# A change to a kernel

A Trainium2 kernel in raw Bass. Each change is traced through the code before it is run; then its result is given, and at the end why.

## The inputs

From the reference program:

~~~python
kernel_name = 'mk_gps_d1_gnn_r32_7830a0'
~~~

The reference program's inputs, by name, type and shape:

~~~text
x: float32 [3125, 256]
src: int32 [53125]
dst: int32 [53125]
edge_type_64: int32 [53125]
L0_gnn_query_emb: float32 [256]
L0_gnn_Wq: float32 [256, 256]
L0_gnn_bq: float32 [256]
L0_gnn_Wk: float32 [256, 256]
L0_gnn_bk: float32 [256]
L0_gnn_Wv: float32 [256, 256]
L0_gnn_bv: float32 [256]
L0_gnn_rel_w: float32 [64, 64]
L0_gnn_Wo: float32 [256, 256]
L0_gnn_bo: float32 [256]
L0_gnn_gamma: float32 [256]
L0_gnn_beta: float32 [256]
L0_mix_Wq: float32 [256, 256]
L0_mix_Wkv: float32 [512, 256]
L0_mix_Wproj: float32 [256, 256]
L0_mix_bproj: float32 [256]
L0_ffn_gate_w: float32 [256, 8]
L0_ffn_gate_b: float32 [8]
L0_ffn_W1: float32 [8, 256, 512]
L0_ffn_b1: float32 [8, 512]
L0_ffn_W2: float32 [8, 512, 256]
L0_ffn_b2: float32 [8, 256]
~~~

## The kernel

This version passes the check below. Parts that the changes do not touch are left out, as marked.

~~~python
from contextlib import ExitStack
# ... lines 2 to 7 stand in the diff
AX = mybir.AxisListType
P = 128
N = 3125
C = 256
NT = (N + P - 1) // P
E_REAL = 53125
ET = (E_REAL + P - 1) // P
H, D = 4, 64
NREL = 64
MD = 32
NS = ET + NT - 1
SC = 4
SP_ = NS // SC
G = 4
NG = NS // G
UN = 10
RG = 5
BIG = 1.0e30
EPS = 1.0e-5
# ... lines 27 to 29 left out
class Seq:
    def __init__(self, eng, sem, base=0, per=None):
        self.eng, self.sem, self.base, self.n, self.per = eng, sem, base, 0, per
    def __call__(self, ins):
        ins.then_inc(self.sem, 1)
        self.n += 1
        self.eng.wait_ge(self.sem, self.base + self.n)
    def close(self):
        assert self.per is None or self.n == self.per, (self.n, self.per)
def wait(eng, sem, count):
# ... lines 40 to 59 stand in the diff
            sp.dma_start(WQM[:, :, :], d["m_WqT"].rearrange("(k p) n -> p k n", p=P)).then_inc(s_ld, 16)
            for j, n in enumerate(("g_bq", "g_bk", "g_bv")):
# ... lines 62 to 77 stand in the diff
            v.memset(T["onesr"][:, :], 1.0).then_inc(s_one, 1)
            v.memset(T["zero"][:, :], 0.0).then_inc(s_one, 1)
            v.wait_ge(s_id, 3)
            q(v.tensor_copy(T["iota_f"][:, :], T["iota_i"][:, :]))
            q(v.tensor_copy(T["iota_p"][:, :], T["iota_pi"][:, :]))
# ... lines 83 to 149 stand in the diff
            pe.wait_ge(s_ld, 160)
# ... lines 151 to 182 stand in the diff
def phase_steps(nc, sem, T, d):
    s_ld, s_v, s_io, s_pe, s_cp, s_g, s_st, s_rdy, s_tr, s_ev = (sem("st_" + n) for n in
        ("loads", "vector", "iota", "products", "copied", "gathered", "stored", "ready", "transposed", "evac"))
    EI, rows, DL = T["EI"], T["rows"], T["DL"]
    with nc.Block() as block:
        @block.sync
        def _(sp):
# ... lines 190 to 197 stand in the diff
            pool.iota(T["t_i"][0:1, :], [[1, ET]], base=0, channel_multiplier=0).then_inc(s_io, 1)
            pool.iota(T["s_i"][:, :], [[SP_, SC]], base=0, channel_multiplier=1).then_inc(s_io, 1)
            pool.wait_ge(s_cp, 1)
            for c in range(SC):
                pool.indirect_dma_start(EI[0:SP_, c, :], None, d["edges"], bass.IndirectOffsetOnAxis(ap=T["tI"][0:SP_, c:c + 1], axis=0)).then_inc(s_g, 16)
        @block.vector
        def _(v):
            q = Seq(v, s_v)
            v.wait_ge(s_ld, 16)
# ... lines 207 to 210 left out
            q(v.tensor_copy(T["st"][0:1, :], T["t_i"][0:1, :]))
            v.tensor_tensor(T["st"][0:1, 1:ET], T["st"][0:1, 1:ET], T["hi"][0:1, 0:ET - 1], ALU.add).then_inc(s_rdy, 1)
            q(v.tensor_copy(T["s_f"][:, :], T["s_i"][:, :]))
            v.wait_ge(s_pe, 1)
            for c in range(SC):
                q(v.tensor_scalar(T["junk"][:, :], T["ps_a"][:, 0:ET], T["s_f"][:, c:c + 1], None, ALU.is_le, ALU.add,
                                  accum_out=T["cnt"][:, c:c + 1]))
            q(v.tensor_scalar(T["cnt"][:, :], T["cnt"][:, :], -1.0, None, ALU.add))
            q(v.tensor_tensor(T["bS"][:, :], T["s_f"][:, :], T["cnt"][:, :], ALU.subtract))
# ... lines 220 to 226 stand in the diff
                q(v.tensor_copy(DL[0:R, c, :], EI[0:R, c, 0:P]))
                q(v.tensor_scalar(DL[0:R, c, :], DL[0:R, c, :], T["b128"][0:R, c:c + 1], -1.0, ALU.subtract, ALU.max))
                q(v.tensor_scalar(DL[0:R, c, :], DL[0:R, c, :], float(P), None, ALU.min))
                q(v.tensor_scalar(T["valid"][0:R, c, :], DL[0:R, c, :], 0.0, None, ALU.is_ge))
                q(v.tensor_scalar(T["junk"][0:R, 0:P], DL[0:R, c, :], float(P), None, ALU.is_lt))
                q(v.tensor_tensor(T["valid"][0:R, c, :], T["valid"][0:R, c, :], T["junk"][0:R, 0:P], ALU.mult))
                for nb, pen in ((1, "penf"), (2, "penb")):
                    q(v.tensor_tensor(T[pen][0:R, c, :], EI[0:R, c, 0:P], EI[0:R, c, nb * P:(nb + 1) * P], ALU.not_equal))
                    q(v.tensor_tensor(T[pen][0:R, c, :], T[pen][0:R, c, :], T["valid"][0:R, c, :], ALU.mult))
# ... lines 236 to 242 stand in the diff
            q(v.tensor_copy(T["DC"][:, :], T["ps_b"][:, 0:NS]))
        @block.tensor
        def _(pe):
            pe.wait_ge(s_rdy, 1)
            pe.matmul(T["ps_a"][:, 0:ET], T["onesr"][0:1, :], T["st"][0:1, :], start=True, stop=True).then_inc(s_pe, 1)
            pe.wait_ge(s_v, 12)
            for c in range(SC):
                m = pe.transpose(T["ps_a"][0:1, c * SP_:(c + 1) * SP_], T["bS"][0:SP_, c:c + 1], T["ident"][0:SP_, 0:SP_])
# ... lines 251 to 264 left out
def feed_indices(a, T, ixs, s_ix, s_used):
    def group(j, u):
        g = UN * j + u
        wait(a, s_used, g - RG + 1)
        a.copy(ixs[:, u % RG, :], T["SRC"][:, bass.ds(g * G, G)]).then_inc(s_ix, 1)
    each_group(a, group)
def gather_rows(pool, table, ixs, rows, s_ix, s_g):
    def group(j, u):
        pool.wait_ge(s_ix, UN * j + u + 1)
        pool.nop(nofuse=True)
        for k in range(G):
            c0 = ((u % RG) * G + k) * C
            pool.indirect_dma_start(rows[:, c0:c0 + C], None, table,
                                    bass.IndirectOffsetOnAxis(ap=ixs[:, u % RG, k:k + 1], axis=0)).then_inc(s_g[u % RG][k], 16)
# ... lines 279 to 281 left out
def phase_scores(nc, sem, T, d):
    s_bc = [sem(f"sc_rows{h}") for h in range(2)]
    s_g = [[sem(f"sc_gathered{h}{k}") for k in range(G)] for h in range(RG)]
    s_ix, s_oh, s_q, s_ku, s_pr, s_done, s_ld, s_rel = (sem("sc_" + n) for n in
        ("indices", "onehots", "products", "modified", "multiplied", "reduced", "loads", "relations"))
    with nc.Block() as block:
        @block.sync
        def _(sp):
            sp.dma_start(T["rel"][:, :], d["g_rel_w"]).then_inc(s_ld, 16)
            def group(j, u):
                g, h = UN * j + u, u % 2
                wait(sp, s_oh, 2 * g - 2)
                sp.dma_start(T["dlb"][:, h, :], d["dl_rows"][bass.ds(g * G, G), :].rearrange("s e -> (s e)").unsqueeze(0).broadcast_to([P, G * P])).then_inc(s_bc[h], 16)
                sp.dma_start(T["tyb"][:, h, :], d["ty_rows"][bass.ds(g * G, G), :].rearrange("s e -> (s e)").unsqueeze(0).broadcast_to([NREL, G * P])).then_inc(s_bc[h], 16)
            each_group(sp, group)
        @block.scalar
        def _(a):
            feed_indices(a, T, T["ixs"], s_ix, s_ku)
        @block.gpsimd
        def _(pool):
# ... lines 302 to 352 stand in the diff
    R, B = SP_, SC * H
    ST, SX, F, penL, LR, E4, CR = (T[n] for n in ("ST", "SX", "F", "penL", "LR", "E4", "CR"))
    S4 = T["S"][:, :].rearrange("p (c s h) -> p c h s", c=SC, h=H)
    def flat(t):
        return t[0:R, :, :].rearrange("p b e -> p (b e)")
    def by_head(pen):
        return pen[0:R, :, :].unsqueeze(2).broadcast_to([R, SC, H, P])
    with nc.Block() as block:
        @block.tensor
        def _(pe):
# ... lines 363 to 366 left out
            for w in range(2):
# ... lines 368 to 371 left out
                m.then_inc(s_e, 1)
# ... lines 373 to 376 left out
            pe.wait_ge(s_x, 1)
# ... lines 378 to 382 left out
        def _(a):
            a.wait_ge(s_in, 1)
            a.activation(ST[0:R, :, :], ST[0:R, :, :], ACT.Exp).then_inc(s_x, 1)
        @block.vector
        def _(v):
# ... lines 388 to 392 left out
            def direction(w, src, out, pen, edge, end, order):
# ... lines 394 to 398 left out
                v.tensor_copy(LR[0:R, 1, :].rearrange("p (c h) -> p c h", h=H),
                              T["rp"][0:R, :].unsqueeze(2).broadcast_to([R, SC, H])).then_inc(s_lr, 1)
                v.wait_ge(s_e, w + 1)
                q(v.tensor_copy(T["E2"][0:H, :, :], T["ps_e"][0:H, :, 0:NS]))
                if w == 0:
                    q(v.tensor_tensor_scan(E4[0:H, :], T["E2"][0:H, 1, :], T["E2"][0:H, 0, :], -BIG, ALU.add, ALU.max))
                    q(v.memset(CR[0:H, 0:1], -BIG))
                    v.tensor_copy(CR[0:H, 1:NS], E4[0:H, 0:NS - 1]).then_inc(s_c, 1)
                else:
                    q(v.tensor_tensor_scan(E4[0:H, ::-1], T["E2"][0:H, 1, ::-1], T["E2"][0:H, 0, ::-1], -BIG, ALU.add, ALU.max))
                    q(v.memset(CR[0:H, NS - 1:NS], -BIG))
                    v.tensor_copy(CR[0:H, 0:NS - 1], E4[0:H, 1:NS]).then_inc(s_c, 1)
# ... lines 411 to 417 left out
            v.tensor_tensor(flat(ST), flat(ST), flat(SX), ALU.subtract).then_inc(s_in, 1)
# ... lines 419 to 421 left out
def phase_aggregate(nc, sem, T, d):
    s_g = [[sem(f"ag_gathered{h}{k}") for k in range(G)] for h in range(RG)]
    s_ix, s_oh, s_w, s_o, s_acc = (sem("ag_" + n) for n in ("indices", "onehots", "weighted", "products", "added"))
    A = C + H
    with nc.Block() as block:
# ... lines 427 to 433 left out
        def _(pe):
            def group(j, u):
                g, h = UN * j + u, u % 2
                pe.wait_ge(s_oh, (g + 1) * G)
                pe.wait_ge(s_w, g + 1)
                wait(pe, s_acc, (g - 1) * G + 1)
                for k in range(G):
# ... lines 441 to 443 left out
                    pe.matmul(o[:, C:A], lhs, T["S"][:, bass.ds((g * G + k) * H, H)], start=True, stop=True).then_inc(s_o, 1)
            each_group(pe, group)
        @block.vector
        def _(v):
            v.memset(T["ACC"][:, :], 0.0).then_inc(s_acc, 1)
            def weigh(j, u):
                g, h = UN * j + u, u % 2
                wait(v, s_o, (g - 1) * G)
                for k in range(G):
                    v.tensor_scalar(T["PM"][:, h, k, :], T["iota_f"][:, :], T["DC"][:, bass.ds(g * G + k, 1)], None, ALU.is_equal).then_inc(s_oh, 1)
                for k in range(G):
                    v.wait_ge(s_g[u % RG][k], landed(j, u))
                v.tensor_tensor(T["WV"][:, h, :].rearrange("p (x d) -> p x d", d=D),
                                T["VG"][:, (u % RG) * G * C:(u % RG + 1) * G * C].rearrange("p (x d) -> p x d", d=D),
# ... lines 458 to 468 stand in the diff
                weigh(0, u)
                add(0, u - 1)
            with v.Fori(1, NG // UN, 1) as j:
                weigh(j, 0)
                add(j - 1, UN - 1)
                for u in range(1, UN):
                    weigh(j, u)
                    add(j, u - 1)
            add(NG // UN - 1, UN - 1)
def phase_combine(nc, sem, T, d):
    s_ld, s_w, s_vt, s_i, s_v, s_c, s_pe, s_ct, s_m, s_a, s_t, s_tc, s_y, s_q, s_sq, s_g, s_xf, s_nd, s_ra, s_gl = (sem("cb_" + n) for n in
        ("loads", "weights", "v_rows", "iota", "vector", "context", "context_turned", "context_copied", "mix_matrix", "scalar",
         "turned", "turned_copied", "rows", "mixed", "variance", "gates", "normed", "denominators", "reciprocals", "logits"))
    A = C + H
    X, rstd, nmr, QT, ACC, Y = (T[n] for n in ("X", "rstd", "nmr", "QT", "ACC", "Y"))
    CH = [(n0, min(512, NT * P - n0)) for n0 in range(0, NT * P, 512)]
    with nc.Block() as block:
        @block.sync
        def _(sp):
            sp.dma_start(T["Wo"][:, :, :], d["g_Wo"].rearrange("(k p) n -> p k n", p=P)).then_inc(s_ld, 16)
            sp.dma_start(T["WP"][:, :, :], d["m_WprojT"].rearrange("(k p) n -> p k n", p=P)).then_inc(s_ld, 16)
            sp.dma_start(T["GW"][:, :, :], d["f_gate_w"].rearrange("(k p) n -> p k n", p=P)).then_inc(s_ld, 16)
            for j, n in enumerate(("g_bo", "m_bproj")):
                sp.dma_start(T["brow2"][0:1, j * C:(j + 1) * C], d[n].rearrange("(a n) -> a n", a=1)).then_inc(s_ld, 16)
            sp.dma_start(T["gbrow"][0:1, :], d["f_gate_b"].rearrange("(a n) -> a n", a=1)).then_inc(s_ld, 16)
            for n in ("gamma", "beta"):
                sp.dma_start(T[n][:, :], d["g_" + n].rearrange("(a n) -> a n", a=1).broadcast_to([P, C])).then_inc(s_ld, 16)
            def rows(i):
                wait(sp, s_vt, i)
                sp.dma_start(T["Vt"][:, :], d["vtab"][bass.ds(i * P, P), :]).then_inc(s_w, 16)
# ... lines 499 to 502 left out
        def _(pool):
            pool.iota(T["bd_o"][:, :], [[0, P]], base=0, channel_multiplier=1).then_inc(s_i, 1)
            pool.iota(T["rank_i"][:, :], [[-1, NEXP]], base=NEXP, channel_multiplier=0).then_inc(s_i, 1)
            pool.iota(T["bd_e"][:, :], [[1, P]], base=0, channel_multiplier=0).then_inc(s_i, 1)
        @block.vector
        def _(v):
# ... lines 509 to 514 left out
            for a in range(2):
                q(v.tensor_scalar(T["KS"][:, a, :], T["BD"][:, :], T["CTX"][:, a, P:P + 1], None, ALU.mult))
                v.tensor_tensor(T["CB"][:, a, :], T["CTX"][:, a, 0:P], T["BD"][:, :], ALU.mult).then_inc(s_c, 1)
# ... lines 518 to 521 left out
            for j, (a, n0, w) in enumerate([(a, n0, w) for a in range(2) for n0, w in CH]):
                v.wait_ge(s_nd, j + 1)
                wait(v, s_ra, j)
                q(v.tensor_scalar(T["dv"][:, 0:w], T["ps_d"][:, j % 2, 0:w], 1e-6, None, ALU.max))
                q(v.reciprocal(T["dv"][:, 0:w], T["dv"][:, 0:w]))
                v.tensor_tensor(QT[:, a, n0:n0 + w], QT[:, a, n0:n0 + w], T["dv"][:, 0:w], ALU.mult).then_inc(s_ra, 1)
            n0 = q.n
# ... lines 529 to 534 left out
            def head(i):
                q = Seq(v, s_v, i * 11 + n0, 11)
                acc = ACC[:, bass.ds(i * A, A)]
# ... lines 538 to 545 left out
                v.tensor_tensor(m3, m3, T["dn"][:, :].unsqueeze(2).broadcast_to([P, H, D]), ALU.mult).then_inc(s_vt, 1)
# ... lines 547 to 552 left out
                v.tensor_tensor(x, x, T["ps_y"][:, C:2 * C], ALU.add).then_inc(s_q, 1)
# ... lines 554 to 558 left out
            def inverse_deviation(k):
                mv = T["mv2"][:, :].rearrange("p (t a) -> p t a", a=2)
                v.tensor_scalar(rstd[:, :], mv[:, :, 1], EPS, None, ALU.add).then_inc(s_sq, 1)
                v.wait_ge(s_a, k)
# ... lines 563 to 582 left out
            def last(i):
                v.wait_ge(s_t, i + NT)
                v.tensor_scalar(T["xn2"][:, :], X[:, bass.ds(i, 1), :].rearrange("p a c -> p (a c)"), rstd[:, bass.ds(i, 1)], nmr[:, bass.ds(i, 1)],
                                ALU.mult, ALU.add).then_inc(s_xf, 1)
# ... lines 587 to 634 left out
        def _(pe):
# ... lines 636 to 648 left out
            def head(i):
                pe.wait_ge(s_vt, i + 1)
                pe.transpose(T["ps_t2"][:, 0, :], T["msg"][:, 0:P], T["ident"][:, :])
                pe.transpose(T["ps_t2"][:, 1, :], T["msg"][:, P:C], T["ident"][:, :]).then_inc(s_t, 1)
                pe.wait_ge(s_tc, 2 * i + 2)
                wait(pe, s_q, i)
# ... lines 655 to 659 left out
                pe.matmul(T["ps_y"][:, C:2 * C], T["onesr"][0:1, :], T["brow2"][0:1, C:2 * C], start=False, stop=True).then_inc(s_y, 1)
# ... lines 661 to 663 left out
            def gates(i):
                pe.wait_ge(s_xf, i + 1)
                pe.transpose(T["ps_t2"][:, 0, :], T["xn2"][:, 0:P], T["ident"][:, :])
                pe.transpose(T["ps_t2"][:, 1, :], T["xn2"][:, P:C], T["ident"][:, :]).then_inc(s_t, 1)
                pe.wait_ge(s_tc, 2 * NT + 2 * i + 2)
                wait(pe, s_g, i)
                for k in range(2):
                    pe.matmul(T["ps_y"][:, 0:NEXP], T["mT"][:, k, :], T["GW"][:, k, :], start=(k == 0), stop=False)
                pe.matmul(T["ps_y"][:, 0:NEXP], T["onesr"][0:1, :], T["gbrow"][0:1, :], start=False, stop=True).then_inc(s_gl, 1)
# ... lines 673 to 676 left out
def phase_experts(nc, sem, T, d):
    s_w = [sem(f"ex_weights{h}") for h in range(2)]
    s_b, s_h, s_hg, s_y, s_acc, s_ct, s_cc, s_o = (sem("ex_" + n) for n in
# ... lines 680 to 683 left out
    X, XF = T["X"], T["XF"]
    with nc.Block() as block:
        @block.sync
        def _(sp):
# ... lines 688 to 695 left out
            for t in range(NT):
                r = min(P, N - t * P)
                sp.dma_start(d["out"][t * P:t * P + r, :], X[0:r, t, :]).then_inc(s_o, 16)
            sp.wait_ge(s_o, 16 * NT)
        @block.tensor
        def _(pe):
            pe.wait_ge(s_b, 16)
            for t in range(NT):
                if t:
                    pe.wait_ge(s_cc, t)
                pe.transpose(T["ps_w"][0:NEXP, 0:P], T["CW"][:, t, :], T["ident"][:, :]).then_inc(s_ct, 1)
# ... lines 707 to 736 left out
        def _(a):
            for t in range(NT):
                a.wait_ge(s_ct, t + 1)
                a.copy(T["cT"][0:NEXP, :], T["ps_w"][0:NEXP, 0:P]).then_inc(s_cc, 1)
            for e in range(NEXP):
                a.wait_ge(s_w[e % 2], 48 * (e // 2 + 1))
                def chunk(j):
                    g = e * NCH + j
                    a.wait_ge(s_y, g * TC + NT)
                    for m in range(HC):
                        a.wait_ge(s_h, g * HC + m + 1)
                        a.activation(T["HT"][:, m, :].rearrange("p (w n) -> p w n", w=2), T["ps_h"][:, m % 2, :, 0:CW_ // 2], ACT.Gelu,
                                     bias=T["b1"][:, e % 2, m:m + 1]).then_inc(s_hg, 1)
# ... lines 750 to 753 left out
        def _(v):
            for t in range(NT):
                v.wait_ge(s_y, t + 1)
                v.tensor_tensor(X[:, t, :], X[:, t, :], T["ps_o2"][:, 0, 0:C], ALU.add).then_inc(s_acc, 1)
            for e in range(NEXP):
                with v.Fori(0, NCH, 1) as j:
                    for t in range(TC):
                        n = (e * NCH + j) * TC + t
                        v.wait_ge(s_y, n + 1 + NT)
                        v.wait_ge(s_acc, n + NT)
                        x = X[:, bass.ds(j * TC + t, 1), :].rearrange("p a c -> p (a c)")
                        v.scalar_tensor_tensor(out=x, in0=T["ps_o2"][:, t % 2, 0:C], scalar=T["CW"][:, bass.ds(j * TC + t, 1), e:e + 1].rearrange("p a b -> p (a b)"),
                                               in1=x, op0=ALU.mult, op1=ALU.add).then_inc(s_acc, 1)
DRAM_IN = ["x", "edges", "g_query", "g_Wq", "g_bq", "g_Wk", "g_bk", "g_Wv", "g_bv", "g_rel_w", "g_Wo", "g_bo", "g_gamma",
           "g_beta", "m_WqT", "m_WkvT", "m_WprojT", "m_bproj", "f_gate_w", "f_gate_b", "f_W1", "f_b1", "f_W2", "f_b2"]
# ... lines 769 to 776 stand in the diff
        T = {}
        def sbuf(stack, spec):
            for n, (shape, dt) in spec.items():
                T[n] = stack.enter_context(nc.sbuf_tensor(n, list(shape), dt))
        def psum(stack, spec):
            for n, (shape, dt) in spec.items():
                T[n] = stack.enter_context(nc.psum_tensor(n, list(shape), dt))
        sbuf(ctx, {"X": ((P, NT, C), F32), "rstd": ((P, NT), F32), "nmr": ((P, NT), F32), "QT": ((P, 2, NT * P), F32),
                   "CTX": ((P, 2, P + 1), F32), "iota_f": ((P, P), F32), "iota_p": ((P, 1), F32), "ident": ((P, P), F32),
# ... lines 786 to 813 stand in the diff
            with ExitStack() as ph:
                sbuf(ph, {"ST": ((P, SC * H, P), F32), "SX": ((P, SC * H, P), F32), "F": ((P, SC * H, P), F32),
                          "penL": ((P, SC * H, P), F32), "LR": ((P, 2, SC * H), F32), "rp": ((P, SC), F32),
                          "E2": ((H, 2, NS), F32), "E4": ((H, NS), F32), "CR": ((H, NS), F32), "inj": ((P, SC * H), F32)})
                psum(ph, {"ps_s": ((P, SC, 512), F32), "ps_e": ((P, 2, 512), F32), "ps_c2": ((P, SC * H), F32)})
                phase_softmax_weights(nc, sem, T, d)
            with ExitStack() as ph:
                sbuf(ph, {"VG": ((P, RG * G * C), F32), "WV": ((P, 2, G * C), F32), "PM": ((P, 2, G, P), F32), "ixv": ((P, RG, G), I32)})
                psum(ph, {"ps_o": ((P, 2 * G, 512), F32)})
                phase_aggregate(nc, sem, T, d)
            if dbg == "S":
                s_o = sem("s_o")
                with nc.Block() as block:
                    @block.sync
                    def _(sp):
                        sp.dma_start(d["out_S"], T["S"][:, :]).then_inc(s_o, 16)
                        sp.dma_start(d["out_A"], T["ACC"][:, :]).then_inc(s_o, 16)
# ... lines 831 to 833 left out
        with ExitStack() as ph:
# ... lines 835 to 843 left out
            phase_combine(nc, sem, T, d)
        with ExitStack() as ph:
# ... lines 846 to 848 left out
            phase_experts(nc, sem, T, d)
# ... lines 850 to 883 left out
~~~

## The check

Each version is built for the chip and then run in the instruction-level simulator with its race detector on. The run must end, and the outputs must be finite and agree with the reference within bounds. A version can fail by a data race, a semaphore race, a deadlock, NaN or inf, wrong values, a read of memory that it has not written, or a refusal by the build. The simulator fills memory that was never written with NaN and refuses most reads of bytes that still belong to an earlier tile.

## Change 1, to the kernel above

~~~diff
--- before.py
+++ after.py
@@ -2,6 +2,7 @@
 import concourse.bass as bass
 from concourse import mybir
 F32 = mybir.dt.float32
+BF16 = mybir.dt.bfloat16
 I32 = mybir.dt.int32
 ALU = mybir.AluOpType
 ACT = mybir.ActivationFunctionType
@@ -40,20 +41,30 @@
     if isinstance(count, int) and count <= 0:
         return
     eng.wait_ge(sem, count)
+def each_tile(eng, body):
+    body(0, 0)
+    with eng.Fori(0, (NT - 1) // 2, 1) as j:
+        body(2 * j + 1, 1)
+        body(2 * j + 2, 0)
+def load_values(nc, engine, ap, high):
+    return nc.values_load_multi_w_load_instructions(ap, engines=(engine,), min_val=0, max_val=high,
+                                                    skip_runtime_bounds_check_because="the step list holds node blocks only")[1]
 def phase_project(nc, sem, T, d):
-    s_ld, s_x, s_v, s_a, s_t, s_tc, s_mm = (sem(n) for n in
-        ("pj_loads", "pj_x", "pj_vector", "pj_scalar", "pj_transposed", "pj_xnT", "pj_products"))
-    s_id, s_one, s_kv, s_ctx, s_e, s_sq, s_xn, s_kvb, s_k, s_mn, s_ev = (sem(n) for n in
-        ("pj_iota", "pj_const", "pj_kv_stored", "pj_context", "pj_exp", "pj_sqrt", "pj_xn", "pj_kv_ready", "pj_k", "pj_min", "pj_evac"))
+    s_ld, s_x, s_id, s_one, s_v, s_sq, s_a, s_p = (sem("pj_" + n) for n in
+        ("loads", "x", "iota", "constants", "vector", "variance", "deviation", "pool"))
+    s_xn, s_t, s_tc, s_mm, s_r, s_e, s_vb, s_k, s_qf, s_q3, s_kvb, s_ctx = (sem("pj_" + n) for n in
+        ("normed", "turned", "turned_copied", "products", "negative_part", "exp", "v_copied", "evacuated", "q_ready", "q_split",
+         "kv_ready", "context"))
+    s_kv = [sem(f"pj_kv_stored{h}") for h in range(2)]
     X, W, WQM, rstd, nmr = T["X"], T["W"], T["WQM"], T["rstd"], T["nmr"]
-    stats, xnb, xnT, kvb, mn, ex, kb, vb = (T[n] for n in ("stats", "xnb", "xnT", "kvb", "mn", "ex", "kb", "vb"))
-    ps_t, ps_n, ps_q, ps_c = T["ps_t"], T["ps_n"], T["ps_q"], T["ps_c"]
-    NLOAD = 8 + 4 + 1
+    xnb, xnT, kvb, ex, kb, vb, qf = (T[n] for n in ("xnb", "xnT", "kvb", "ex", "kb", "vb", "qf"))
+    ps_t, ps_n, ps_c = T["ps_t"], T["ps_n"], T["ps_c"]
+    XQ = 5
     with nc.Block() as block:
         @block.sync
         def _(sp):
-            for t in range(0, NT, 5):
-                sp.dma_start(X[:, t:t + 5, :], d["x"][t * P:(t + 5) * P, :].rearrange("(t p) c -> p t c", p=P)).then_inc(s_x, 16)
+            for t in range(0, NT, NT // XQ):
+                sp.dma_start(X[:, t:t + NT // XQ, :], d["x"][t * P:(t + NT // XQ) * P, :].rearrange("(t p) c -> p t c", p=P)).then_inc(s_x, 16)
             for j, n in enumerate(("g_Wq", "g_Wk", "g_Wv")):
                 sp.dma_start(W[:, :, j * C:(j + 1) * C], d[n].rearrange("(k p) n -> p k n", p=P)).then_inc(s_ld, 16)
             sp.dma_start(W[:, :, 3 * C:5 * C], d["m_WkvT"].rearrange("(k p) n -> p k n", p=P)).then_inc(s_ld, 16)
@@ -62,16 +73,33 @@
                 sp.dma_start(T["brow"][0:1, j * C:(j + 1) * C], d[n].rearrange("(a n) -> a n", a=1)).then_inc(s_ld, 16)
             for k in range(2):
                 sp.dma_start(T["qe"][:, k:k + 1], d["g_query"][k * P:(k + 1) * P].rearrange("(p a) -> p a", a=1)).then_inc(s_ld, 16)
-            with sp.Fori(0, NT, 1) as i:
+            def store(i, h):
                 sp.wait_ge(s_kvb, 2 * i + 2)
-                sp.dma_start(d["ktab"][bass.ds(i * P, P), :], kvb[:, 0:C]).then_inc(s_kv, 16)
-                sp.dma_start(d["vtab"][bass.ds(i * P, P), :], kvb[:, C:2 * C]).then_inc(s_kv, 16)
-            sp.wait_ge(s_kv, 32 * NT)
+                sp.dma_start(d["ktab"][bass.ds(i * P, P), :], kvb[:, h, 0:C]).then_inc(s_kv[h], 16)
+                sp.dma_start(d["vtab"][bass.ds(i * P, P), :], kvb[:, h, C:2 * C]).then_inc(s_kv[h], 16)
+            each_tile(sp, store)
+            for h in range(2):
+                sp.wait_ge(s_kv[h], 32 * ((NT + 1 - h) // 2))
         @block.gpsimd
         def _(pool):
             pool.iota(T["iota_i"][:, :], [[1, P]], base=0, channel_multiplier=0).then_inc(s_id, 1)
             pool.iota(T["iota_pi"][:, :], [[1, 1]], base=0, channel_multiplier=1).then_inc(s_id, 1)
             pool.iota(T["node_i"][:, :], [[P, NT]], base=0, channel_multiplier=1).then_inc(s_id, 1)
+            def split(i, h):
+                q = Seq(pool, s_p, 4 * i, 4)
+                def part(n):
+                    return T["Q3"][:, bass.ds(i * 3 * C + n * C, C)]
+                pool.wait_ge(s_qf, i + 1)
+                pool.nop(nofuse=True)
+                q(pool.tensor_copy(part(0), qf[:, h, :]))
+                q(pool.tensor_tensor(qf[:, h, :], qf[:, h, :], part(0), ALU.subtract))
+                pool.nop(nofuse=True)
+                q(pool.tensor_copy(part(1), qf[:, h, :]))
+                q(pool.tensor_tensor(qf[:, h, :], qf[:, h, :], part(1), ALU.subtract))
+                q.close()
+                pool.nop(nofuse=True)
+                pool.tensor_copy(part(2), qf[:, h, :]).then_inc(s_q3, 1)
+            each_tile(pool, split)
         @block.vector
         def _(v):
             q = Seq(v, s_v)
@@ -83,67 +111,94 @@
             q(v.tensor_copy(T["mask"][:, :], T["node_i"][:, :]))
             q(v.tensor_scalar(T["mask"][:, :], T["mask"][:, :], float(N), None, ALU.is_lt))
             v.tensor_scalar(T["ident"][:, :], T["iota_f"][:, :], T["iota_p"][:, 0:1], None, ALU.is_equal).then_inc(s_one, 1)
+            v.wait_ge(s_ld, 16 * 10)
+            q(v.tensor_scalar(T["qe"][:, :], T["qe"][:, :], 0.1, None, ALU.mult))
+            v.wait_ge(s_one, 3)
+            for k in range(2):
+                v.tensor_scalar(T["qbc"][:, k, :], T["onesr"][:, :], T["qe"][:, k:k + 1], None, ALU.mult).then_inc(s_sq, 1)
             for t in range(NT):
-                if t % 5 == 0:
-                    v.wait_ge(s_x, 80)
-                q(v.bn_stats(stats[:, 0:6], X[:, t, :]))
-                q(v.bn_aggr(T["mv"][:, t, :], stats[:, 0:6]))
-            q(v.tensor_scalar(rstd[:, :], T["mv"][:, :, 1], EPS, None, ALU.add))
-            v.engine_nop().then_inc(s_sq, 1)
+                if t == 0:
+                    v.wait_ge(s_x, 16 * XQ)
+                v.bn_stats(T["stats"][:, t, :], X[:, t, :]).then_inc(s_v, 1)
+                q.n += 1
+            for t in range(NT):
+                v.wait_ge(s_v, q.n - NT + t + 1)
+                v.bn_aggr(T["mv"][:, t, :], T["stats"][:, t, :]).then_inc(s_v, 1)
+            q.n += NT
+            v.wait_ge(s_v, q.n)
+            v.tensor_scalar(rstd[:, :], T["mv"][:, :, 1], EPS, None, ALU.add).then_inc(s_sq, 1)
+            v.wait_ge(s_mm, 1)
+            q(v.tensor_copy(T["bias"][:, 0:512], ps_n[:, 0, 0, :]))
+            q(v.tensor_copy(T["bias"][:, 512:768], ps_n[:, 0, 1, 0:256]))
+            q(v.tensor_scalar(T["bias"][:, 0:C], T["bias"][:, 0:C], 0.125, None, ALU.mult))
             v.wait_ge(s_a, 1)
             q(v.reciprocal(rstd[:, :], rstd[:, :]))
             q(v.tensor_tensor(nmr[:, :], T["mv"][:, :, 0], rstd[:, :], ALU.mult))
             q(v.tensor_scalar(nmr[:, :], nmr[:, :], -1.0, None, ALU.mult))
-            v.wait_ge(s_ld, 16 * 10)
-            q(v.tensor_scalar(T["qe"][:, :], T["qe"][:, :], 0.1, None, ALU.mult))
-            v.wait_ge(s_one, 3)
-            for k in range(2):
-                q(v.tensor_scalar(T["qbc"][:, k, :], T["onesr"][:, :], T["qe"][:, k:k + 1], None, ALU.mult))
-            v.engine_nop().then_inc(s_sq, 1)
-            v.wait_ge(s_mm, 1)
-            q(v.tensor_copy(T["bias"][:, 0:512], ps_n[:, 0, :]))
-            q(v.tensor_copy(T["bias"][:, 512:768], ps_n[:, 1, 0:256]))
-            q(v.tensor_scalar(T["bias"][:, 0:C], T["bias"][:, 0:C], 0.125, None, ALU.mult))
-            n0 = q.n
-            v.memset(T["vb"][:, :, :], 0.0).then_inc(s_v, 1)
-            n0 += 1
-            def tile(i):
-                q = Seq(v, s_v, i * 3 + n0, 3)
-                wait(v, s_t, i)
-                v.tensor_scalar(xnb[:, :], X[:, bass.ds(i, 1), :].rearrange("p a c -> p (a c)"), rstd[:, bass.ds(i, 1)],
+            for h in range(2):
+                q(v.tensor_copy(vb[:, h, :, P:P + 1], T["onesr"][:, 0:2].unsqueeze(2)))
+            def normalise(i, h):
+                wait(v, s_t, i - 1)
+                v.tensor_scalar(xnb[:, h, :], X[:, bass.ds(i, 1), :].rearrange("p a c -> p (a c)"), rstd[:, bass.ds(i, 1)],
                                 nmr[:, bass.ds(i, 1)], ALU.mult, ALU.add).then_inc(s_xn, 1)
+            def evacuate(i, h):
                 v.wait_ge(s_mm, i + 2)
-                v.scalar_tensor_tensor(out=T["QN"][:, bass.ds(i * C, C)], in0=ps_n[:, 0, 0:C], scalar=0.125,
-                                       in1=T["bias"][:, 0:C], op0=ALU.mult, op1=ALU.add).then_inc(s_ev, 1)
-                wait(v, s_kv, i * 32)
-                v.tensor_tensor(kvb[:, 0:C], ps_n[:, 0, C:2 * C], T["bias"][:, C:2 * C], ALU.add).then_inc(s_kvb, 1)
-                v.tensor_tensor(kvb[:, C:2 * C], ps_n[:, 1, 0:C], T["bias"][:, 2 * C:3 * C], ALU.add).then_inc(s_kvb, 1)
-                wait(v, s_e, i)
-                v.tensor_scalar(mn[:, 0:C], ps_n[:, 1, C:2 * C], 0.0, None, ALU.min).then_inc(s_mn, 1)
-                v.tensor_scalar(mn[:, C:2 * C], ps_q[:, 0:C], 0.0, None, ALU.min).then_inc(s_mn, 1)
-                wait(v, s_ctx, i)
-                q(v.tensor_copy(vb[:, :, 0:P], ps_n[:, 2, 0:C].rearrange("p (a c) -> p a c", a=2)))
+                wait(v, s_q3, i - 1)
+                v.scalar_tensor_tensor(out=qf[:, h, :], in0=ps_n[:, h, 0, 0:C], scalar=0.125,
+                                       in1=T["bias"][:, 0:C], op0=ALU.mult, op1=ALU.add).then_inc(s_qf, 1)
+                if not isinstance(i, int) or i >= 2:
+                    v.wait_ge(s_kv[h], (i - h) * 16)
+                v.tensor_tensor(kvb[:, h, 0:C], ps_n[:, h, 0, C:2 * C], T["bias"][:, C:2 * C], ALU.add).then_inc(s_kvb, 1)
+                v.tensor_tensor(kvb[:, h, C:2 * C], ps_n[:, h, 1, 0:C], T["bias"][:, 2 * C:3 * C], ALU.add).then_inc(s_kvb, 1)
                 v.wait_ge(s_e, i + 1)
-                q(v.scalar_tensor_tensor(out=kb[:, :], in0=ps_n[:, 1, C:2 * C], scalar=0.0, in1=ex[:, 0:C], op0=ALU.max, op1=ALU.add))
-                q(v.scalar_tensor_tensor(out=T["QT"][:, :, bass.ds(i * P, P)], in0=ps_q[:, 0:C].rearrange("p (a c) -> p a c", a=2),
-                                         scalar=0.0, in1=ex[:, C:2 * C].rearrange("p (a c) -> p a c", a=2), op0=ALU.max, op1=ALU.add))
-                q.close()
-                v.tensor_copy(vb[:, :, P:P + 1], T["mask"][:, bass.ds(i, 1)].unsqueeze(1).broadcast_to([P, 2, 1])).then_inc(s_k, 1)
-            tile(0)
-            with v.Fori(1, NT, 1) as i:
-                tile(i)
+                v.scalar_tensor_tensor(out=T["QT"][:, :, bass.ds(i * P, P)], in0=ps_n[:, h, 2, C:2 * C].rearrange("p (a c) -> p a c", a=2),
+                                       scalar=0.0, in1=ex[:, h, C:2 * C].rearrange("p (a c) -> p a c", a=2), op0=ALU.max, op1=ALU.add).then_inc(s_v, 1)
+                wait(v, s_ctx, i - 1)
+                v.scalar_tensor_tensor(out=kb[:, h, :], in0=ps_n[:, h, 1, C:2 * C], scalar=0.0, in1=ex[:, h, 0:C], op0=ALU.max,
+                                       op1=ALU.add).then_inc(s_v, 1)
+                v.wait_ge(s_v, q.n + 2 * i + 2)
+                v.tensor_scalar(kb[:, h, :], kb[:, h, :], T["mask"][:, bass.ds(i, 1)], None, ALU.mult).then_inc(s_k, 1)
+            normalise(0, 0)
+            normalise(1, 1)
+            evacuate(0, 0)
+            with v.Fori(0, (NT - 3) // 2, 1) as j:
+                normalise(2 * j + 2, 0)
+                evacuate(2 * j + 1, 1)
+                normalise(2 * j + 3, 1)
+                evacuate(2 * j + 2, 0)
+            normalise(NT - 1, 0)
+            evacuate(NT - 2, 1)
+            evacuate(NT - 1, 0)
             v.wait_ge(s_ctx, NT + 1)
-            q = Seq(v, s_v, n0 + 3 * NT)
-            q(v.tensor_copy(T["CTX"][:, :, :], ps_c[:, :, :]))
+            v.tensor_copy(T["CTX"][:, :, :], ps_c[:, :, :]).then_inc(s_v, 1)
         @block.scalar
         def _(a):
-            a.wait_ge(s_sq, 1)
+            a.wait_ge(s_sq, 3)
             a.activation(rstd[:, :], rstd[:, :], ACT.Sqrt).then_inc(s_a, 1)
-            with a.Fori(0, NT, 1) as i:
+            def copy_turned(i, h):
                 a.wait_ge(s_t, i + 1)
-                a.copy(xnT[:, :, :], ps_t[:, :, :]).then_inc(s_tc, 1)
-                a.wait_ge(s_mn, 2 * i + 2)
-                a.activation(ex[:, :], mn[:, :], ACT.Exp).then_inc(s_e, 1)
+                wait(a, s_mm, i)
+                a.copy(xnT[:, h, :, :], ps_t[:, :, :]).then_inc(s_tc, 1)
+            def parts(i, h):
+                a.wait_ge(s_mm, i + 2)
+                wait(a, s_k, i - 1)
+                a.activation(ex[:, h, 0:C], ps_n[:, h, 1, C:2 * C], ACT.Relu, scale=-1.0).then_inc(s_r, 1)
+                a.activation(ex[:, h, C:2 * C], ps_n[:, h, 2, C:2 * C], ACT.Relu, scale=-1.0).then_inc(s_r, 1)
+                wait(a, s_ctx, i - 1)
+                a.copy(vb[:, h, :, 0:P], ps_n[:, h, 2, 0:C].rearrange("p (a c) -> p a c", a=2)).then_inc(s_vb, 1)
+                a.wait_ge(s_r, 2 * i + 2)
+                a.activation(ex[:, h, :], ex[:, h, :], ACT.Exp, scale=-1.0).then_inc(s_e, 1)
+            copy_turned(0, 0)
+            copy_turned(1, 1)
+            parts(0, 0)
+            with a.Fori(0, (NT - 3) // 2, 1) as j:
+                copy_turned(2 * j + 2, 0)
+                parts(2 * j + 1, 1)
+                copy_turned(2 * j + 3, 1)
+                parts(2 * j + 2, 0)
+            copy_turned(NT - 1, 0)
+            parts(NT - 2, 1)
+            parts(NT - 1, 0)
         @block.tensor
         def _(pe):
             pe.wait_ge(s_one, 3)
@@ -151,32 +206,51 @@
             pe.wait_ge(s_sq, 2)
             for b, (c0, c1) in enumerate(((0, 512), (512, 768))):
                 for k in range(2):
-                    pe.matmul(ps_n[:, b, 0:c1 - c0], T["qbc"][:, k, :], W[:, k, c0:c1], start=(k == 0), stop=False)
-                m = pe.matmul(ps_n[:, b, 0:c1 - c0], T["onesr"][0:1, :], T["brow"][0:1, c0:c1], start=False, stop=True)
+                    pe.matmul(ps_n[:, 0, b, 0:c1 - c0], T["qbc"][:, k, :], W[:, k, c0:c1], start=(k == 0), stop=False)
+                m = pe.matmul(ps_n[:, 0, b, 0:c1 - c0], T["onesr"][0:1, :], T["brow"][0:1, c0:c1], start=False, stop=True)
             m.then_inc(s_mm, 1)
             for a in range(2):
                 pe.matmul(ps_c[:, a, :], T["zero"][:, 0:P], T["zero"][:, 0:P + 1], start=True, stop=False, skip_group_check=True)
-            def tile(i):
+            def turn(i, h):
                 pe.wait_ge(s_xn, i + 1)
-                pe.transpose(ps_t[:, 0, :], xnb[:, 0:P], T["ident"][:, :])
-                pe.transpose(ps_t[:, 1, :], xnb[:, P:C], T["ident"][:, :]).then_inc(s_t, 1)
+                wait(pe, s_tc, i)
+                pe.transpose(ps_t[:, 0, :], xnb[:, h, 0:P], T["ident"][:, :])
+                pe.transpose(ps_t[:, 1, :], xnb[:, h, P:C], T["ident"][:, :]).then_inc(s_t, 1)
+            def project(i, h):
                 pe.wait_ge(s_tc, i + 1)
-                wait(pe, s_k, i)
+                wait(pe, s_k, i - 1)
+                wait(pe, s_vb, i - 1)
                 for b, (c0, c1) in enumerate(((0, 512), (512, 1024), (1024, 1280))):
                     for k in range(2):
-                        pe.matmul(ps_n[:, b, 0:c1 - c0], xnT[:, k, :], W[:, k, c0:c1], start=(k == 0), stop=(k == 1))
+                        pe.matmul(ps_n[:, h, b, 0:c1 - c0], xnT[:, h, k, :], W[:, k, c0:c1], start=(k == 0), stop=(k == 1))
                 for o in range(2):
                     for k in range(2):
-                        m = pe.matmul(ps_q[:, o * P:(o + 1) * P], WQM[:, k, o * P:(o + 1) * P], xnT[:, k, :],
-                                      start=(k == 0), stop=(k == 1))
+                        m = pe.matmul(ps_n[:, h, 2, C + o * P:C + (o + 1) * P], WQM[:, k, o * P:(o + 1) * P], xnT[:, h, k, :],
+                                      start=(k == 0), stop=(k == 1), skip_group_check=True)
                 m.then_inc(s_mm, 1)
+            def context(i, h):
                 pe.wait_ge(s_k, i + 1)
+                pe.wait_ge(s_vb, i + 1)
                 for a in range(2):
-                    m = pe.matmul(ps_c[:, a, :], kb[:, a * P:(a + 1) * P], vb[:, a, :], start=False, stop=False, skip_group_check=True)
+                    m = pe.matmul(ps_c[:, a, :], kb[:, h, a * P:(a + 1) * P], vb[:, h, a, :], start=False, stop=False, skip_group_check=True)
                 m.then_inc(s_ctx, 1)
-            tile(0)
-            with pe.Fori(1, NT, 1) as i:
-                tile(i)
+            pe.wait_ge(s_v, 5 + 2 * NT + 3)
+            turn(0, 0)
+            turn(1, 1)
+            project(0, 0)
+            with pe.Fori(0, (NT - 3) // 2, 1) as j:
+                turn(2 * j + 2, 0)
+                project(2 * j + 1, 1)
+                context(2 * j, 0)
+                turn(2 * j + 3, 1)
+                project(2 * j + 2, 0)
+                context(2 * j + 1, 1)
+            turn(NT - 1, 0)
+            project(NT - 2, 1)
+            context(NT - 3, 0)
+            project(NT - 1, 0)
+            context(NT - 2, 1)
+            context(NT - 1, 0)
             for a in range(2):
                 m = pe.matmul(ps_c[:, a, :], T["zero"][:, 0:P], T["zero"][:, 0:P + 1], start=False, stop=True, skip_group_check=True)
             m.then_inc(s_ctx, 1)
@@ -190,8 +264,8 @@
             sp.dma_start(T["last_i"][0:1, :], d["edges"][:, P - 1:P].rearrange("t a -> a t"), allow_slow_non_contiguous=True).then_inc(s_ld, 16)
             sp.wait_ge(s_rdy, 2)
             for c in range(SC):
-                sp.dma_start(d["dl_rows"][c * SP_:(c + 1) * SP_, :], DL[0:SP_, c, :]).then_inc(s_st, 16)
-                sp.dma_start(d["ty_rows"][c * SP_:(c + 1) * SP_, :], rows[0:SP_, c, :]).then_inc(s_st, 16)
+                sp.dma_start(d["dl_rows"][c * SP_:(c + 1) * SP_, :], rows[0:SP_, 0, c, :]).then_inc(s_st, 16)
+                sp.dma_start(d["ty_rows"][c * SP_:(c + 1) * SP_, :], rows[0:SP_, 1, c, :]).then_inc(s_st, 16)
             sp.wait_ge(s_st, 2 * SC * 16)
         @block.gpsimd
         def _(pool):
@@ -220,7 +294,8 @@
             v.tensor_copy(T["tI"][:, :], T["cnt"][:, :]).then_inc(s_cp, 1)
             q(v.tensor_scalar(T["b128"][:, :], T["bS"][:, :], float(P), None, ALU.mult))
             v.wait_ge(s_pe, 2)
-            q(v.tensor_copy(T["bRow"][0:1, :], T["ps_a"][0:1, 0:NS]))
+            q(v.tensor_scalar(T["qRow"][0:1, :], T["ps_a"][0:1, 0:NS], float(3 * C), None, ALU.mult))
+            q(v.tensor_scalar(T["aRow"][0:1, :], T["ps_a"][0:1, 0:NS], float(C + H), None, ALU.mult))
             v.wait_ge(s_g, 16 * SC)
             R = SP_
             for c in range(SC):
@@ -236,7 +311,8 @@
                     q(v.tensor_scalar(T[pen][0:R, c, :], T[pen][0:R, c, :], -BIG, None, ALU.mult))
                 q(v.tensor_scalar(T["valid"][0:R, c, :], T["valid"][0:R, c, :], -1.0, BIG, ALU.add, ALU.mult))
                 q(v.tensor_copy(T["srow"][0:R, c, :], EI[0:R, c, 3 * P:4 * P]))
-                q(v.tensor_copy(rows[0:R, c, :], EI[0:R, c, 4 * P:5 * P]))
+                q(v.tensor_copy(rows[0:R, 1, c, :], EI[0:R, c, 4 * P:5 * P]))
+                q(v.tensor_copy(rows[0:R, 0, c, :], DL[0:R, c, :]))
             v.engine_nop().then_inc(s_rdy, 1)
             v.wait_ge(s_pe, 3)
             q(v.tensor_copy(T["SRC"][:, :], T["ps_a"][:, 0:NS]))
@@ -302,51 +378,78 @@
             gather_rows(pool, d["ktab"], T["ixs"], T["KG"], s_ix, s_g)
         @block.tensor
         def _(pe):
-            pe.wait_ge(s_rel, 1)
+            pe.wait_ge(s_rel, 6)
             def group(j, u):
                 g, h = UN * j + u, u % 2
                 pe.wait_ge(s_oh, 2 * g + 2)
                 wait(pe, s_pr, g - 1)
+                at = load_values(nc, mybir.EngineType.PE, T["qRow"][0:1, bass.ds(g * G, G)], (NT - 1) * 3 * C)
                 for k in range(G):
-                    b = pe.value_load(T["bRow"][0:1, bass.ds(g * G + k, 1)], min_val=0, max_val=NT - 1)
-                    pe.matmul(T["ps_qe"][:, h, k, :], T["PT"][:, h, k * P:(k + 1) * P], T["QN"][:, bass.ds(b * C, C)], start=True, stop=True)
-                    m = pe.matmul(T["ps_u"][:, h, k, :], T["OT"][:, h, k * P:(k + 1) * P], T["rel"][:, :], start=True, stop=True)
+                    for n in range(3):
+                        pe.matmul(T["ps_qe"][:, h, k, :], T["PT"][:, h, k * P:(k + 1) * P], T["Q3"][:, bass.ds(at[k] + n * C, C)],
+                                  start=(n == 0), stop=(n == 2))
+                    for n in range(3):
+                        m = pe.matmul(T["ps_u"][:, h, k, :], T["OT"][:, h, k * P:(k + 1) * P], T["rel3"][:, n, :],
+                                      start=(n == 0), stop=(n == 2))
                 m.then_inc(s_q, 1)
             each_group(pe, group)
         @block.vector
         def _(v):
             v.wait_ge(s_ld, 16)
-            v.tensor_scalar(T["rel"][:, :], T["rel"][:, :], 0.2, None, ALU.mult).then_inc(s_rel, 1)
+            q = Seq(v, s_rel)
+            q(v.tensor_scalar(T["rel"][:, :], T["rel"][:, :], 0.2, None, ALU.mult))
+            q(v.tensor_copy(T["rel3"][:, 0, :], T["rel"][:, :]))
+            q(v.tensor_tensor(T["rel"][:, :], T["rel"][:, :], T["rel3"][:, 0, :], ALU.subtract))
+            q(v.tensor_copy(T["rel3"][:, 1, :], T["rel"][:, :]))
+            q(v.tensor_tensor(T["rel"][:, :], T["rel"][:, :], T["rel3"][:, 1, :], ALU.subtract))
+            q(v.tensor_copy(T["rel3"][:, 2, :], T["rel"][:, :]))
             def onehots(j, u):
                 g, h = UN * j + u, u % 2
                 v.wait_ge(s_bc[h], 32 * (j * (UN // 2) + u // 2 + 1))
                 wait(v, s_q, g - 1)
                 v.tensor_scalar(T["PT"][:, h, :], T["dlb"][:, h, :], T["iota_p"][:, 0:1], None, ALU.is_equal).then_inc(s_oh, 1)
                 v.tensor_scalar(T["OT"][:, h, :], T["tyb"][:, h, :], T["iota_p"][0:NREL, 0:1], None, ALU.is_equal).then_inc(s_oh, 1)
-            def finish(j, u):
+            def modify(j, u):
                 g, h = UN * j + u, u % 2
                 for k in range(G):
                     v.wait_ge(s_g[u % RG][k], landed(j, u))
                 v.wait_ge(s_q, g + 1)
-                wait(v, s_done, g)
+                wait(v, s_done, g - 1)
                 KG = T["KG"][:, (u % RG) * G * C:(u % RG + 1) * G * C]
-                v.tensor_tensor(T["KU"][:, :].rearrange("p (s h d) -> p s h d", s=G, h=H), KG.rearrange("p (s h d) -> p s h d", s=G, h=H),
+                v.tensor_tensor(T["KU"][:, h, :].rearrange("p (s h d) -> p s h d", s=G, h=H), KG.rearrange("p (s h d) -> p s h d", s=G, h=H),
                                 T["ps_u"][:, h, :, :].unsqueeze(2).broadcast_to([P, G, H, D]), ALU.add).then_inc(s_ku, 1)
+            def multiply(j, u):
+                g, h = UN * j + u, u % 2
                 v.wait_ge(s_ku, g + 1)
-                v.tensor_tensor(T["KU"][:, :], T["KU"][:, :], T["ps_qe"][:, h, :, :].rearrange("p s c -> p (s c)"), ALU.mult).then_inc(s_pr, 1)
+                v.tensor_tensor(T["KU"][:, h, :], T["KU"][:, h, :], T["ps_qe"][:, h, :, :].rearrange("p s c -> p (s c)"), ALU.mult).then_inc(s_pr, 1)
+            def reduce(j, u):
+                g, h = UN * j + u, u % 2
                 v.wait_ge(s_pr, g + 1)
-                v.tensor_reduce(T["S"][:, bass.ds(g * G * H, G * H)], T["KU"][:, :].rearrange("p (x d) -> p x d", d=D), AX.X, ALU.add).then_inc(s_done, 1)
+                v.tensor_reduce(T["S"][:, bass.ds(g * G * H, G * H)], T["KU"][:, h, :].rearrange("p (x d) -> p x d", d=D), AX.X, ALU.add).then_inc(s_done, 1)
+            def ahead(j, u):
+                return (j, u - 1) if u else (j - 1, UN - 1)
             onehots(0, 0)
-            for u in range(1, UN):
+            onehots(0, 1)
+            modify(0, 0)
+            for u in range(2, UN):
+                multiply(0, u - 2)
                 onehots(0, u)
-                finish(0, u - 1)
+                modify(0, u - 1)
+                reduce(0, u - 2)
             with v.Fori(1, NG // UN, 1) as j:
-                onehots(j, 0)
-                finish(j - 1, UN - 1)
-                for u in range(1, UN):
+                for u in range(UN):
+                    one = ahead(j, u)
+                    two = ahead(*one)
+                    multiply(*two)
                     onehots(j, u)
-                    finish(j, u - 1)
-            finish(NG // UN - 1, UN - 1)
+                    modify(*one)
+                    reduce(*two)
+            last = NG // UN - 1
+            multiply(last, UN - 2)
+            modify(last, UN - 1)
+            reduce(last, UN - 2)
+            multiply(last, UN - 1)
+            reduce(last, UN - 1)
 def phase_softmax_weights(nc, sem, T, d):
     s_v, s_pe, s_in, s_lr, s_e, s_c, s_x, s_ev = (sem("sm_" + n) for n in
         ("vector", "rows", "ready", "ends", "ends_turned", "carry", "exp", "evac"))
@@ -458,11 +561,11 @@
                                 T["S"][:, bass.ds(g * G * H, G * H)].unsqueeze(2).broadcast_to([P, G * H, D]), ALU.mult).then_inc(s_w, 1)
             def add(j, u):
                 g, h = UN * j + u, u % 2
+                at = load_values(nc, mybir.EngineType.DVE, T["aRow"][0:1, bass.ds(g * G, G)], (NT - 1) * A)
                 for k in range(G):
-                    b = v.value_load(T["bRow"][0:1, bass.ds(g * G + k, 1)], min_val=0, max_val=NT - 1)
                     v.wait_ge(s_o, g * G + k + 1)
                     v.wait_ge(s_acc, g * G + k + 1)
-                    acc = T["ACC"][:, bass.ds(b * A, A)]
+                    acc = T["ACC"][:, bass.ds(at[k], A)]
                     v.tensor_tensor(acc, acc, T["ps_o"][:, h * G + k, 0:A], ALU.add).then_inc(s_acc, 1)
             weigh(0, 0)
             for u in range(1, UN):
@@ -769,8 +872,8 @@
 def build(nc, d, dbg=None):
     d["ktab"] = nc.dram_tensor("ktab", (NT * P, C), F32).ap()
     d["vtab"] = nc.dram_tensor("vtab", (NT * P, C), F32).ap()
-    d["dl_rows"] = nc.dram_tensor("dl_rows", (NS, P), F32).ap()
-    d["ty_rows"] = nc.dram_tensor("ty_rows", (NS, P), F32).ap()
+    d["dl_rows"] = nc.dram_tensor("dl_rows", (NS, P), BF16).ap()
+    d["ty_rows"] = nc.dram_tensor("ty_rows", (NS, P), BF16).ap()
     with ExitStack() as ctx:
         def sem(name):
             return ctx.enter_context(nc.semaphore(name))
@@ -786,28 +889,28 @@
                    "onesr": ((P, P), F32), "zero": ((P, P + 1), F32)})
         sbuf(ctx, {"CW": ((P, NT, NEXP), F32), "ACC": ((P, NT * (C + H)), F32)})
         with ExitStack() as gnn:
-            sbuf(gnn, {"QN": ((P, NT * C), F32)})
+            sbuf(gnn, {"Q3": ((P, NT * 3 * C), BF16)})
             with ExitStack() as ph:
                 sbuf(ph, {"W": ((P, 2, 5 * C), F32), "WQM": ((P, 2, C), F32), "brow": ((1, 3 * C), F32), "qe": ((P, 2), F32),
-                          "qbc": ((P, 2, P), F32), "bias": ((P, 3 * C), F32), "stats": ((P, 6), F32), "mv": ((P, NT, 2), F32),
-                          "xnb": ((P, C), F32), "xnT": ((P, 2, P), F32), "kvb": ((P, 2 * C), F32), "mn": ((P, 2 * C), F32),
-                          "ex": ((P, 2 * C), F32), "kb": ((P, C), F32), "vb": ((P, 2, P + 1), F32), "mask": ((P, NT), F32),
+                          "qbc": ((P, 2, P), F32), "bias": ((P, 3 * C), F32), "stats": ((P, NT, 6), F32), "qf": ((P, 2, C), F32), "mv": ((P, NT, 2), F32),
+                          "xnb": ((P, 2, C), F32), "xnT": ((P, 2, 2, P), F32), "kvb": ((P, 2, 2 * C), F32),
+                          "ex": ((P, 2, 2 * C), F32), "kb": ((P, 2, C), F32), "vb": ((P, 2, 2, P + 1), F32), "mask": ((P, NT), F32),
                           "iota_i": ((P, P), I32), "iota_pi": ((P, 1), I32), "node_i": ((P, NT), I32)})
-                psum(ph, {"ps_n": ((P, 3, 512), F32), "ps_q": ((P, 512), F32), "ps_t": ((P, 2, P), F32), "ps_c": ((P, 2, P + 1), F32)})
+                psum(ph, {"ps_n": ((P, 2, 3, 512), F32), "ps_t": ((P, 2, P), F32), "ps_c": ((P, 2, P + 1), F32)})
                 phase_project(nc, sem, T, d)
-            sbuf(gnn, {"SRC": ((P, NS), I32), "DC": ((P, NS), F32), "bRow": ((1, NS), I32), "penf": ((P, SC, P), F32),
+            sbuf(gnn, {"SRC": ((P, NS), I32), "DC": ((P, NS), F32), "qRow": ((1, NS), I32), "aRow": ((1, NS), I32), "penf": ((P, SC, P), F32),
                        "penb": ((P, SC, P), F32), "valid": ((P, SC, P), F32), "S": ((P, NS * H), F32)})
             with ExitStack() as ph:
                 sbuf(ph, {"last_i": ((1, ET), I32), "t_i": ((1, ET), I32), "hi": ((1, ET), F32), "st": ((1, ET), F32),
                           "s_i": ((P, SC), I32), "s_f": ((P, SC), F32), "junk": ((P, ET), F32), "cnt": ((P, SC), F32),
                           "bS": ((P, SC), F32), "b128": ((P, SC), F32), "tI": ((P, SC), I32), "EI": ((P, SC, 5 * P), I32),
-                          "DL": ((P, SC, P), F32), "rows": ((P, SC, P), F32), "srow": ((P, SC, P), F32)})
+                          "DL": ((P, SC, P), F32), "rows": ((P, 2, SC, P), BF16), "srow": ((P, SC, P), F32)})
                 psum(ph, {"ps_a": ((P, 512), F32), "ps_b": ((P, 512), F32)})
                 phase_steps(nc, sem, T, d)
             with ExitStack() as ph:
-                sbuf(ph, {"dlb": ((P, 2, G * P), F32), "tyb": ((NREL, 2, G * P), F32), "ixs": ((P, RG, G), I32),
-                          "KG": ((P, RG * G * C), F32), "PT": ((P, 2, G * P), F32), "OT": ((NREL, 2, G * P), F32),
-                          "rel": ((NREL, D), F32), "KU": ((P, G * C), F32)})
+                sbuf(ph, {"dlb": ((P, 2, G * P), BF16), "tyb": ((NREL, 2, G * P), BF16), "ixs": ((P, RG, G), I32),
+                          "KG": ((P, RG * G * C), F32), "PT": ((P, 2, G * P), BF16), "OT": ((NREL, 2, G * P), BF16), "rel3": ((NREL, 3, D), BF16),
+                          "rel": ((NREL, D), F32), "KU": ((P, 2, G * C), F32)})
                 psum(ph, {"ps_qe": ((P, 2, G, C), F32), "ps_u": ((P, 2, G, 2 * D), F32)})
                 T["ps_u"] = T["ps_u"][:, :, :, 0:D]
                 phase_scores(nc, sem, T, d)
~~~

### Trace

**Step 1. The diff in order.**
- BF16 is added.
- `each_tile` and `load_values` are new helpers.
- The projection semaphores are renamed and `s_kv` becomes two.
- Sync: X loads keep five pieces. Stores go through `kvb[:, h]`.
- Pool: new `split` writes three bf16 parts of q into `Q3`.
- Vector: `stats` is per tile, and `qbc` and the rstd increments of `s_sq` move. `tile` becomes `normalise` and `evacuate`, the mask moves to `kb`, and the ones column of `vb` is set once.
- Scalar: `copy_turned` and `parts`. Relu and the copy into `vb` read `ps_n`.
- Tensor: `turn`, `project`, `context`. `ps_q` moves into `ps_n[:, h, 2, C:]`.
- Steps: `rows` becomes bf16 with two planes. `bRow` becomes `qRow` and `aRow`.
- Scores: three-part products, `rel3`, double `KU`, a deeper pipeline.
- Aggregate: `aRow` offsets.
- Build: shapes and dtypes follow.

**Step 2. Constants and helpers.** ET = 416, NS = 440, SP_ = 110, NG = 110, NT = 25. `each_tile` gives tile 0, then 12 trips: 1,2 up to 23,24. Parity h matches i on each call.

**Step 3. Does `pe.wait_ge(s_v, 5 + 2 * NT + 3)` name the right event?** The vector q calls are iota_f, iota_p, two on mask, and qe: 5. Then 25 bn_stats and 25 bn_aggr give 55. Three bias operations give 58, and the wait is for 58. So PE overwrites `ps_n[:, 0]` only after the bias reads. Reciprocal, two on nmr and two on vb bring q.n to 63. `evacuate(i)` adds two and waits for 63 + 2i + 2, which covers both the QT and kb writes before kb is masked. Each bn_aggr waits for its own bn_stats (6 + t).

**Step 4. `s_sq`.** The two `qbc` increments precede the rstd one on one in-order engine. PE waits for 2 and Scalar for 3, so neither passes early. `qe` is waited for through q before `qbc` reads it.

**Step 5. Transpose ring.** `normalise(2)` waits `s_t` >= 1, so turn(0) has read `xnb[:, 0]`. `turn(1)` waits `s_tc` >= 1, so `ps_t` has been copied. `copy_turned(2)` waits `s_mm` >= 2. The bias gives 1 and project(0) gives 2, so `xnT[:, 0]` is free.

**Step 6. `ps_n` reuse.** `project(2)` waits `s_k` >= 1 and `s_vb` >= 1. The first follows all reads by evacuate(0) on the vector queue. The second follows both Relu reads and the vb copy on Scalar. Banks: six for `ps_n`, one for `ps_t` (1024 bytes), one for `ps_c` (1032 bytes), eight in all.

**Step 7. Groups in bank 2 of a half.** The v columns finish (k = 0, 1), then o = 0 finishes, then o = 1. A start clears bits over the bank, but no earlier group still accumulates. Data is untouched, as the Trainium skill's PSUM page says. `ps_c` is another bank.

**Step 8. ex, kb, vb, qf.** parts(i) waits `s_k` >= i - 1 before rewriting `ex[:, h]`. evacuate(i-2) had read it by then. kb and vb rewrites wait `s_ctx` >= i - 1, so context(i-2) is done. qf waits `s_q3` >= i - 1, the last pool read of tile i-2. Exp reads after `s_r` >= 2i + 2. Algebra: Relu(-x), then Exp with scale -1, is exp(min(x, 0)). Masking kb while vb holds ones gives the same context and key sum.

**Step 9. Stores.** evacuate(2) waits `s_kv[0]` >= 32, tile 0's two stores. evacuate(3) waits `s_kv[1]` >= 32. Middle trip: evacuate(13) waits for 192, tiles 1 to 11. The final waits are 416 and 384, for 13 and 12 tiles. Full sums only are waited for.

**Step 10. Can the skewed projection stop?** PE: turn 0, turn 1, project 0. Vector: normalise 0 and 1, evacuate 0, which needs `s_mm` 2 and `s_e` 1. Scalar reaches parts(0) after copy_turned(1), which needs turn(1) only. First trip: turn(2) needs normalise(2), issued after evacuate(0). project(1) feeds evacuate(1), and context(0) needs `s_k` 1. evacuate(2) needs `s_ctx` 1, already passed. Last trip j = 10: turns 22 and 23, projects 21 and 22, contexts 20 and 21. The tails finish turn 24, projects 23 and 24, contexts 22 to 24. No cycle.

**Step 11. Do two engines touch one bank at once?** After project(i), Vector reads `ps_n[:, h, 1, 0:C]` for the V rows of kvb. Scalar may be running Relu on `ps_n[:, h, 1, C:2 * C]`, the same bank, and no semaphore separates them. The PSUM page says simultaneous reads by these two engines collide on the chip. Both are reads of disjoint bytes, so no stored value depends on their order. Whether the simulator's detector reports a read pair is not shown. This stays an open risk. PE writes, by contrast, never share a bank with a live reader (step 6).

**Step 12. Pool split.** The four q calls match base 4i and per = 4. Each subtraction waits for its rounding. Operands are SBUF only, in matching partitions. Three bf16 parts keep about 24 bits of q. The one-hot is exact in bf16, so the sum restores q closely. `rel3` is the same, with six increments against `pe.wait_ge(s_rel, 6)`.

**Step 13. Steps phase.** DL lies in -1..128 and types below 64, both exact in bf16. Both planes of `rows` are written before `s_rdy` 2. The bf16 DRAM tables and SBUF tiles agree, so no DMA casts. `qRow` is at most 24 * 768 and `aRow` at most 24 * 260, exact integers written for all NS. Lines 251 to 264 are left out; the shown waits include those on `s_rdy` and `s_pe`.

**Step 14. Scores pipeline.** PE group g waits `s_pr` >= g - 1, so multiply(g-2) has freed `ps_qe` and `ps_u`. onehots(g) waits `s_q` >= g - 1. modify(g) waits `s_done` >= g - 1, freeing `KU[:, h]`. Prologue: u = 9 does multiply 7, onehots 9, modify 8, reduce 7. j = 1, u = 0 does 8, 10, 9, 8. u = 1 does 9, 11, 10, 9. The tail ends at 109. In `ps_qe` two k share a bank, but each three-part group ends before the next starts. `ps_u[:, h]` fills one bank. The KG ring follows `s_ku`, still raised by the only reader.

**Step 15. Space.** The always-live tensors are about 81 KB, Q3 38.4 KB, and the index and S tensors about 20 KB. Softmax adds about 40 KB, for roughly 180 KB of about 208 KiB, far from the limit.

**Step 16. Weighing.** Waits, counts, parity and precision hold in every printed place. The riskiest new access is PE rewriting `ps_n[:, h]` under two reading engines, closed by `wait(pe, s_k, i - 1)` with `wait(pe, s_vb, i - 1)`. The residual doubt is the unordered pair of reads in bank 1 (step 11), which would be B if reported. The forecast is a pass.

Verdict before the run: it passes the check (chance of passing: 75 in 100).

### Result

The version failed with a data race.

~~~text
PsumBankConflict: PSUM bank conflict (core 0): Activation READ(ps_n) and the earlier DVE READ(ps_n) both use PSUM bank 1, partitions 0-31, and nothing orders them: the earlier instruction is DVE instruction #74 and engine Activation is only synchronized with DVE instructions through #71.
Prior Instruction I-351 : DVE TensorTensor out=[dt.float32@kvb_set+256:[[1024, 128], [1, 256]]] in=[dt.float32@ps_n_set+512:[[3072, 128], [1, 256]], dt.float32@bias_set+512:[[768, 128], [1, 256]]] op=AluOpType.add  update:S[pj_kv_ready]++1
Current Instruction I-494 : ACT Activation wait:S[pj_products]>=2 out=[dt.float32@ex_set:[[1024, 128], [1, 256]]] in=[dt.float32@ps_n_set+768:[[3072, 128], [1, 256]], 0, -1, 0] func=ActivationFunctionType.Relu  update:S[pj_negative_part]++1
  F
~~~

## Trying a fix

Step 11 found this pair. DVE #74 is the V addition into `kvb[:, h, C:2 * C]`; the Activation Relu waits only for `pj_products` >= 2 and knows DVE through #71. A repair must order that Relu after the addition, whose increment completes count 2i + 2 of `s_kvb`.

~~~diff
--- before.py
+++ after.py
@@ -182,4 +182,5 @@
             def parts(i, h):
                 a.wait_ge(s_mm, i + 2)
+                a.wait_ge(s_kvb, 2 * i + 2)
                 wait(a, s_k, i - 1)
                 a.activation(ex[:, h, 0:C], ps_n[:, h, 1, C:2 * C], ACT.Relu, scale=-1.0).then_inc(s_r, 1)
~~~

The wait puts both `kvb` additions of tile i before its Relus. The later DVE reads of banks 1 and 2 already wait for `s_e` >= i + 1. No cycle appears: those additions need products, earlier `s_q3` and earlier stores, nothing from `parts(i)`. Two increments per tile give 2i + 2, and the next come after Exp of tile i. Space is unchanged; a fault in a later phase, not reached yet, is the main doubt. Chance of passing: 80 in 100.

The patched version passed the check.

The run confirms that ordering the Relus of tile i behind both `kvb` additions removes the reported pair, and that no later fault fails the check; the patched version was not run on a chip. It cures the fault and gives up that overlap. The bank 2 Relu and the `vb` copy are held too; issuing them before the new wait would also leave the bank 1 pair ordered, which is untested. The order named before the run is not the only one that serves: issuing the V addition after `v.wait_ge(s_e, i + 1)` would put it behind the Relu and separate the pair as well.

## Why change 1 failed

The rule is in the Trainium skill's PSUM page: ScalarE and VectorE may not be in one bank and quadrant at once, even when both only read. A run on a chip would go wrong when the reads overlap: the page measures `PSUM_COLLISION` and wrong data for that pairing, disjoint columns included. In the projection phase before the change Vector made every `ps_n` read, and Scalar read only `ps_t` from PSUM.

The trace in hindsight. Step 11 found the exact pair and then discounted it: "Both are reads of disjoint bytes, so no stored value depends on their order." What is stored depends on whether the two reads overlap, and nothing keeps them apart. The doubt about whether a read pair is reported should have weighed towards failure: the check runs with its race detector on, and on tile 0 both engines wait for the same `s_mm` value with nothing between them.

Step 11 looked at bank 1 only. Bank 2 has a Scalar `vb` copy and a Vector `QT` read. They are tied through Exp, which follows the copy in Scalar's queue and raises the `s_e` that Vector awaits. The patched version passes with that order and no further wait.

Step 6 dealt with PE rewriting the banks and asked nothing about an order between the two readers. Step 16 then called that rewrite the riskiest access and ranked the real fault as residual. Its claim that waits hold in every printed place is false, since the wait between these two reads was missing. The counts in steps 3, 9 and 10 hold.

To carry over. When a change brings two different engines among TensorE, ScalarE and VectorE to one PSUM bank, list every pair of their accesses per bank and quadrant, reads against reads included. Require for each pair an order carried by semaphores, directly or through a third engine, even when the columns are disjoint.
